# A change to a kernel

A Trainium2 kernel in raw Bass. Each change is traced through the code before it is run; then its result is given, and at the end why.

## The inputs

From the reference program:

~~~python
kernel_name = 'mk_adj_ffn_d1_adj_r2_55b7b3'
_drawn_inputs = setup_inputs
def setup_inputs(seed: int=0):
    np.random.seed(seed)
    _w = jnp.asarray
    def _rec_inputs():
        import jax
        import jax.numpy as jnp
        _gk = jax.random.key(seed)
        x = 7.22e-05 + 1 * jax.random.normal(jax.random.fold_in(_gk, 1), (1354, 512), jnp.float32)
        _a = jax.random.bernoulli(jax.random.fold_in(_gk, 2), 0.0014771, (1354, 1354))
        _a = jnp.logical_or(_a, jnp.swapaxes(_a, -1, -2))
        _a = jnp.logical_or(_a, jnp.eye(1354, dtype=bool))
        adj = _a.astype(jnp.int32)
        return (x, adj)
    x, adj = _rec_inputs()
    def _L0_gnn_setup():
        import jax, jax.numpy as jnp
        import numpy as np
        N = 4096
        F_IN = 512
        F_OUT = 512
        ALPHA = 0.2
        NEG_INF = -9000000000000000.0
        key = jax.random.key(seed)
        k0, k1, k2, k3, k4 = jax.random.split(key, 5)
        input = jax.random.normal(k0, (N, F_IN), dtype=jnp.float32)
        W = jax.random.normal(k1, (F_IN, F_OUT), dtype=jnp.float32) * np.sqrt(2.0 / (F_IN + F_OUT)).astype(np.float32)
        a1 = jax.random.normal(k2, (F_OUT, 1), dtype=jnp.float32) * 0.05
        a2 = jax.random.normal(k3, (F_OUT, 1), dtype=jnp.float32) * 0.05
        adj = jax.random.randint(k4, (N, N), 0, 2, dtype=jnp.int32)
        return {'input': input, 'adj': adj, 'W': W, 'a1': a1, 'a2': a2}
    _L0_gnn_all = _L0_gnn_setup()
    _L0_gnn_in = {k: v for k, v in _L0_gnn_all.items() if k in ('W', 'a1', 'a2')}
    del _L0_gnn_all
    def _L0_ffn_setup():
        import jax, jax.numpy as jnp
        import numpy as np
        key = jax.random.key(seed)
        ks = jax.random.split(key, 5)
        B, T, D, E = (4, 1024, 512, 8)
        inputs = jax.random.normal(ks[0], (B, T, D), dtype=jnp.float32)
        Wr = jax.random.normal(ks[1], (D, E), dtype=jnp.float32) * 0.02
        br = jnp.zeros((E,), dtype=jnp.float32)
        W1 = jax.random.normal(ks[2], (E, D, D), dtype=jnp.float32) * 0.02
        b1 = jnp.zeros((E, D), dtype=jnp.float32)
        W2 = jax.random.normal(ks[3], (E, D, D), dtype=jnp.float32) * 0.02
        b2 = jnp.zeros((E, D), dtype=jnp.float32)
        return {'inputs': inputs, 'Wr': Wr, 'br': br, 'W1': W1, 'b1': b1, 'W2': W2, 'b2': b2}
    _L0_ffn_all = _L0_ffn_setup()
    _L0_ffn_in = {k: v for k, v in _L0_ffn_all.items() if k in ('Wr', 'br', 'W1', 'b1', 'W2', 'b2')}
    del _L0_ffn_all
    return {'x': x, 'adj': adj, 'L0_gnn_W': _L0_gnn_in['W'], 'L0_gnn_a1': _L0_gnn_in['a1'], 'L0_gnn_a2': _L0_gnn_in['a2'], 'L0_ffn_Wr': _L0_ffn_in['Wr'], 'L0_ffn_br': _L0_ffn_in['br'], 'L0_ffn_W1': _L0_ffn_in['W1'], 'L0_ffn_b1': _L0_ffn_in['b1'], 'L0_ffn_W2': _L0_ffn_in['W2'], 'L0_ffn_b2': _L0_ffn_in['b2']}
def setup_inputs(seed=0):
    import zlib
    import numpy as np
    out = dict(_drawn_inputs(seed))
    spreads = {'L0_ffn_br': (0.0, 0.517), 'L0_ffn_b1': (0.0, 0.8), 'L0_ffn_b2': (0.0, 0.41)}
    factors = {'L0_ffn_Wr': 2.811, 'L0_ffn_W1': 8.0, 'L0_ffn_W2': 5.857}
    for name, (base, spread) in spreads.items():
        noise = np.random.default_rng([zlib.crc32(name.encode()), seed]).standard_normal(out[name].shape)
        drawn = base * np.exp(spread * noise) if base else spread * noise
        out[name] = jnp.asarray(drawn.astype(out[name].dtype))
    for name, factor in factors.items():
        out[name] = (out[name] * factor).astype(out[name].dtype)
    return out
~~~

## The kernel

This version passes the check below. Parts that the changes do not touch are left out, as marked.

~~~python
from contextlib import ExitStack
import concourse.bass as bass
from concourse import mybir
ALU = mybir.AluOpType
ACT = mybir.ActivationFunctionType
AX = mybir.AxisListType
F32 = mybir.dt.float32
F32R = mybir.dt.float32r
BF16 = mybir.dt.bfloat16
I32 = mybir.dt.int32
U32 = mybir.dt.uint32
P = 128
# ... lines 13 to 16 left out
def gat_moe(nc, x, adj, W, a1, a2, Wr, br, W1, b1, W2, b2, out):
    N, D = x.shape
    E = Wr.shape[1]
    KC = D // P
    NT = (N + P - 1) // P
    TAIL = N - (NT - 1) * P
    CAP = N // E - 1
# ... lines 24 to 30 stand in the diff
    BANKS3 = (0, 4, 8, NT)
    assert D == 512 and E == 8 and P < CAP <= 2 * P and CAP == 2 * HALF and NT == 11 and TAIL < P
    x1_d = nc.dram_tensor("x1_rows", [N, ROW], F32).ap()
    def rows(t):
        return TAIL if isinstance(t, int) and t == NT - 1 else P
    def there(t, n=NT):
        return not isinstance(t, int) or 0 <= t < n
    with ExitStack() as ctx:
        def sb(name, shape, dt=F32):
            return ctx.enter_context(nc.sbuf_tensor(name, shape, dt))
        def sem(name):
            return ctx.enter_context(nc.semaphore(name))
        x_all = sb("x_all", [P, NT, ROW])
        h_hi = sb("h_hi", [P, NT, D], F32R)
        h_lo = sb("h_lo", [P, NT, D], F32R)
        w_raw = sb("w_raw", [P, KC, WC])
        w_hi = sb("w_hi", [P, KC, WC], F32R)
        w_lo = sb("w_lo", [P, KC, WC], F32R)
# ... lines 49 to 51 left out
        adj_s = sb("adj_s", [P, 3, N], I32)
        wide = sb("wide", [P, 2, N])
        score2, f2b = wide[:, 0, :], wide[:, 1, :]
        prob = sb("prob", [P, 2, N])
# ... lines 56 to 58 left out
        w1_s, w2_s = w12[:, 0:2, :, :], w12[:, 2:4, :, :]
        xn = w12[:, :, :, :].rearrange("p i c n -> p (i c) n")[:, 0:NT, :]
        ident = sb("ident", [P, P])
        upto = sb("upto", [P, P], BF16)
        ones = sb("ones", [P, P], BF16)
        vecs = sb("vecs", [P, 4, D])
        a_b, wa2_b = (vecs[:, 0, :], vecs[:, 1, :]), vecs[:, 2, :]
        wr_s = sb("wr_s", [P, KC, E])
        br_b = sb("br_b", [P, E])
        b_cols = sb("b_cols", [P, 2, E * KC])
        half = sb("half", [P, 1])
        rev_e = sb("rev_e", [P, E])
        token1 = sb("token1", [P, NT])
        place1 = sb("place1", [P, CAP])
# ... lines 73 to 87 left out
        logit = sb("logit", [P, NT, E])
        lmax = sb("lmax", [P, NT])
        below = sb("below", [P, NT, E])
        first = sb("first", [P, NT, E])
        firstm = sb("firstm", [P, NT])
        expl = sb("expl", [P, NT, E])
# ... lines 94 to 109 stand in the diff
        gx_t = [prob[:, i, 0:KC * CAP].rearrange("p (c n) -> p c n", c=KC) for i in range(2)]
        hid = [adj_s[:, i, 0:KC * CAP].bitcast(F32).rearrange("p (c n) -> p c n", c=KC) for i in range(2)]
        eo_t = [adj_s[:, i, KC * CAP:2 * KC * CAP].bitcast(F32).rearrange("p (c n) -> p c n", c=KC)
# ... lines 113 to 118 stand in the diff
        banks = [ctx.enter_context(nc.psum_tensor(f"bank{i}", [P, 512], F32)) for i in range(8)]
        xt_ps = (banks[0], banks[1])
        h_ps = ((banks[2], banks[3]), (banks[4], banks[5]))
        row_ps, b_ps = (banks[6], banks[7], banks[1]), banks[0]
# ... lines 123 to 129 stand in the diff
        s_w = [sem(f"s_w{c}") for c in range(KC)]
        s_a = [sem("s_a1"), sem("s_a2")]
        s_small, s_bias = sem("s_small"), sem("s_bias")
        s_adj = [sem(f"s_adj{i}") for i in range(3)]
        s_w1 = [sem("s_w1_0"), sem("s_w1_1")]
# ... lines 135 to 143 left out
        s_row, s_f2b, s_bt, s_bc = (sem(n) for n in ("s_row", "s_f2b", "s_bt", "s_bc"))
        s_pen, s_fmax, s_zmax, s_rmax, s_off = (
            sem(n) for n in ("s_pen", "s_fmax", "s_zmax", "s_rmax", "s_off"))
        s_low, s_arg, s_prob, s_rinv = (sem(n) for n in ("s_low", "s_arg", "s_prob", "s_rinv"))
        s_pt = [sem(f"s_pt{b}") for b in range(3)]
        s_phi = [sem(f"s_phi{b}") for b in range(3)]
        s_plo = [sem(f"s_plo{b}") for b in range(3)]
        s_o, s_relu, s_x1 = sem("s_o"), sem("s_relu"), sem("s_x1")
        s_out = [sem("s_out0"), sem("s_out1")]
        s_stat2, s_mv2, s_ve2, s_rstd2, s_xn2 = (
            sem(n) for n in ("s_stat2", "s_mv2", "s_ve2", "s_rstd2", "s_xn2"))
# ... lines 155 to 167 stand in the diff
            return (t - par) * (each // 2) + each
        def after(eng, sem_, t, lag):
            if not isinstance(t, int) or t >= lag:
                eng.wait_ge(sem_, t - (lag - 1))
# ... lines 172 to 179 left out
        def sweep(eng, step, lag, ahead, n, first=2, start=None):
# ... lines 181 to 189 left out
        @block.sync
# ... lines 191 to 197 stand in the diff
                sp.dma_start(a_b[i], a.rearrange("n o -> (n o)").partition_broadcast(P)).then_inc(s_a[i], 16)
            sp.wait_ge(s_w[0], 16)
            for t in range(2, NT):
                load_x(t)
            sp.dma_start(wr_s[:, :, :], Wr.rearrange("(c p) e -> p c e", p=P)).then_inc(s_small, 16)
            sp.dma_start(br_b[:, :], br.partition_broadcast(P)).then_inc(s_small, 16)
            def load_adj(t):
                R = rows(t)
                if t >= 3:
                    sp.wait_ge(s_prob, t - 2)
                sp.dma_start(adj_s[0:R, t % 3, :], adj[t * P:t * P + R, :]).then_inc(s_adj[t % 3], 16)
            def store_out(t):
                R = rows(t)
                sp.wait_ge(s_x1, t + 1)
                sp.dma_start(out[t * P:t * P + R, :], x_all[0:R, t, 0:D]).then_inc(s_out[t % 2], 16)
            def store_x1(t):
                R = rows(t)
                sp.wait_ge(s_rstd2, t + 1)
                sp.dma_start(x1_d[t * P:t * P + R, :], x_all[0:R, t, :]).then_inc(s_out[t % 2], 16)
            def load_w1(e, par):
                v1 = W1[e, :, :] if isinstance(e, int) else W1[bass.ds(e, 1), :, :].rearrange("a k n -> (a k) n")
                after_halves(sp, s_hid, e, 2)
                sp.dma_start(w1_s[:, par, :, :], v1.rearrange("(c p) n -> p c n", p=P)).then_inc(s_w1[par], 16)
            def load_w2(e, par):
                v2 = W2[e, :, :] if isinstance(e, int) else W2[bass.ds(e, 1), :, :].rearrange("a k n -> (a k) n")
                after_halves(sp, s_eo, e, 2)
                sp.dma_start(w2_s[:, par, :, :], v2.rearrange("(c p) n -> p c n", p=P)).then_inc(s_w2[par], 16)
# ... lines 225 to 245 left out
        def _(pool):
# ... lines 247 to 288 left out
            def residual(t):
                R = rows(t)
                pool.wait_ge(s_relu, t + 1)
                pool.tensor_tensor(x_all[0:R, t, 0:D], x_all[0:R, t, 0:D], relu_s[0:R, :], ALU.add).then_inc(s_x1, 1)
            def power2(t):
# ... lines 294 to 304 stand in the diff
                                            bass.IndirectOffsetOnAxis(ap=src[0:HALF, j, e:e + 1], axis=0)
                                            ).then_inc(s_x1g[e], 16)
            def scatter_out(e):
                for j in range(2):
                    pool.wait_ge(s_fin, e * 2 + j + 1)
                    pool.indirect_dma_start(out, bass.IndirectOffsetOnAxis(ap=dest[0:HALF, j, e:e + 1], axis=0),
                                            x1_g[e][0:HALF, j, 0:D], None, bounds_check=N - 1, oob_is_err=False
# ... lines 312 to 321 stand in the diff
                if e < E:
                    pool.wait_ge(s_gt, e - 1)
                    gather_x1(e)
            for e in range(E - 2, E):
# ... lines 326 to 331 stand in the diff
            act.activation(lmax[:, 0:1], half[:, :], ACT.Identity)
            def normal(t):
                R = rows(t)
                act.wait_ge(s_x[t], 16)
# ... lines 336 to 348 left out
            def h_high(t):
                R, par = rows(t), t % 2
                act.wait_ge(s_h, t + 1)
                for j in range(2):
                    ins = act.activation(h_hi[0:R, t, j * H0:(j + 1) * H0], h_ps[par][j][0:R, 0:H0], ACT.Copy)
                ins.then_inc(s_hhi, 1)
# ... lines 355 to 443 left out
            def exps(t):
                R, par = rows(t), t % 2
                act.wait_ge(s_arg, t + 1)
                after(act, s_pt[2], t, 2)
                after(act, s_rinv, t, 2)
                act.activation(prob[0:R, par, :], arg[t % 3][0:R, :], ACT.Exp,
                               accum_out=rsum[0:R, par, :]).then_inc(s_prob, 1)
            def x2_copy(t, par):
                R = rows(t)
                act.wait_ge(s_x2t, t + 1)
                v = x2_ps[:, :].rearrange("p (c n) -> p c n", c=KC)
                act.activation(x2t[:, par, :, 0:R], v[:, :, 0:R], ACT.Copy).then_inc(s_x2, 1)
            def exp_below(b):
                t0, t1 = BATCH[b]
                act.wait_ge(s_below, b + 1)
                act.activation(expl[:, t0:t1, :], below[:, t0:t1, :], ACT.Exp).then_inc(s_expl, 1)
            low_slope(0)
            x_high(10)
            h_high(8)
            exps(0)
            h_high(9)
# ... lines 465 to 479 stand in the diff
                par = t % 2
# ... lines 481 to 484 left out
                if t + 2 < NT:
                    exps(t + 2)
                p_high(t + 1, 1 - par, 1)
# ... lines 488 to 503 stand in the diff
                ins.then_inc(s_gxt, 1)
# ... lines 505 to 512 left out
            def eo_bias_low(e, par):
                act.wait_ge(s_eo, e * 2 + 1)
                after_halves(act, s_y, e, 2)
                for c in range(KC // 2):
                    ins = act.activation(eo_t[par][:, c, :], eo_ps[0][:, c * CAP:(c + 1) * CAP],
                                         ACT.Identity, bias=b_cols[:, 1, bass.ds(e * KC + c, 1)])
                ins.then_inc(s_eol, 1)
            act.wait_ge(s_bc, 1)
            def expert(e, par):
# ... lines 522 to 536 stand in the diff
                dve.wait_ge(s_stat, t + 1)
# ... lines 538 to 603 left out
            def penalty(t):
                R = rows(t)
                adj_in(dve, t)
                dve.tensor_scalar(arg[t % 3][0:R, :], adj_s[0:R, t % 3, :], 0.0, MASKED,
                                  ALU.is_le, ALU.mult).then_inc(s_pen, 1)
# ... lines 609 to 631 left out
            def sum_inverse(t, par):
                R = rows(t)
                dve.wait_ge(s_prob, t + 1)
                after(dve, s_relu, t, 2)
                dve.reciprocal(rinv[0:R, par, :], rsum[0:R, par, :]).then_inc(s_rinv, 1)
            def p_low(t, par, b):
                R = rows(t)
                dve.wait_ge(s_phi[b], t + 1)
                k0, k1 = BANKS3[b], BANKS3[b + 1]
                v = (pt_ps if t else pt0_ps)[b][:, 0:(k1 - k0) * P].rearrange("p (k n) -> p k n", n=P)
                if b < 2:
                    dve.tensor_tensor(pt_lo[:, par, k0:k1, 0:R], v[:, :, 0:R],
                                      pt_hi[:, par, k0:k1, 0:R].bitcast(F32), ALU.subtract).then_inc(s_plo[b], 1)
                else:
                    dve.tensor_tensor(pt_lo[:, par, k0:k1 - 1, 0:R], v[:, 0:k1 - k0 - 1, 0:R],
                                      pt_hi[:, par, k0:k1 - 1, 0:R].bitcast(F32), ALU.subtract)
                    dve.tensor_tensor(pt_lo[0:TAIL, par, k1 - 1, 0:R], v[0:TAIL, k1 - k0 - 1, 0:R],
                                      pt_hi[0:TAIL, par, k1 - 1, 0:R].bitcast(F32), ALU.subtract
                                      ).then_inc(s_plo[b], 1)
# ... lines 651 to 654 left out
            def stats2(t, par):
                R = rows(t)
                dve.wait_ge(s_x1, t + 1)
                dve.bn_stats(stat2[0:R, :], x_all[0:R, t, 0:D]).then_inc(s_stat2, 1)
            def variance2(t, par):
                R = rows(t)
                hold(dve, s_stat2, t + 1)
# ... lines 662 to 677 stand in the diff
                by_e = [P, n, E]
                dve.wait_ge(s_lg, t1)
                dve.tensor_reduce(lmax[:, t0:t1], logit[:, t0:t1, :], AX.X, ALU.max).then_inc(s_lmax, 1)
# ... lines 681 to 688 left out
                dve.tensor_reduce(firstm[:, t0:t1], first[:, t0:t1, :], AX.X, ALU.max).then_inc(s_firstm, 1)
                dve.wait_ge(s_firstm, b + 1)
# ... lines 691 to 738 stand in the diff
            scores(0)
# ... lines 740 to 748 left out
            p_low(0, 0, 0)
            p_low(0, 0, 1)
# ... lines 751 to 764 stand in the diff
            dve.wait_ge(s_const, 8)
            dve.wait_ge(s_small, 32)
            for t in range(1, NT - 1):
# ... lines 768 to 777 left out
                    scores(t + 3)
# ... lines 779 to 812 stand in the diff
                                  ALU.mult).then_inc(s_scale, 1)
                dve.wait_ge(s_scale, e + 1)
                for j in range(2):
                    dve.tensor_scalar(xg[0:HALF, par, j, :], x1_g[e][0:HALF, j, 0:D], x1_g[e][0:HALF, j, D:D + 1],
                                      scale_s[0:HALF, par, j:j + 1], ALU.subtract, ALU.mult).then_inc(s_xg, 1)
            def eo_bias_high(e):
# ... lines 819 to 821 left out
                for c in range(KC // 2, KC):
                    ins = dve.tensor_scalar(eo_t[e % 2][:, c, :], eo_ps[1][:, (c % 2) * CAP:(c % 2 + 1) * CAP],
# ... lines 824 to 829 stand in the diff
                    v = x1_g[e][0:HALF, j, 0:D]
# ... lines 831 to 837 stand in the diff
                if e >= 1:
# ... lines 839 to 842 left out
        def _(pe):
# ... lines 844 to 852 stand in the diff
                if t == 0:
# ... lines 854 to 866 left out
            def h_raw(t, j):
                c0, c1 = ((0, H0), (H0, WC))[j]
# ... lines 869 to 933 left out
            def attend(t, par, b):
# ... lines 935 to 945 left out
                if b == 2:
# ... lines 947 to 961 stand in the diff
                                    start=(c == 0), stop=(c == KC - 1))
                ins.then_inc(s_logit, 1)
            def positions(b):
# ... lines 965 to 979 stand in the diff
                                    start=False, stop=(s == t1 - 2))
                ins.then_inc(s_post, 1)
            def dispatch(b):
# ... lines 983 to 999 stand in the diff
# ... lines 1000 to 1020 left out
            for j in range(2):
                ins = pe.transpose(b_ps[:, j * E * KC:(j + 1) * E * KC], b_rows[:, j, :],
# ... lines 1023 to 1057 stand in the diff
                for c in range(KC):
                    o = (c % 2) * CAP
                    for j in range(2):
# ... lines 1061 to 1068 stand in the diff
                    if f % 2 == 1:
                        ins.then_inc(done, 1)
            def first_layer(e, par):
# ... lines 1072 to 1078 stand in the diff
                after(pe, s_eol, e, 1)
                after(pe, s_eov, e, 1)
                layer(eo_ps, w2_s[:, par, :, :], hid[par], s_eo)
            def out_turn(e, par):
                after_halves(pe, s_fin, e, 1)
                for half_, done in ((0, s_eol), (1, s_eov)):
                    pe.wait_ge(done, e + 1)
                    for j in range(2):
                        for c in range(half_ * KC // 2, (half_ + 1) * KC // 2):
                            ins = pe.transpose(y_ps[j][0:HALF, c * P:(c + 1) * P],
                                               eo_t[par][:, c, j * HALF:(j + 1) * HALF],
                                               ident[:, :])
                        if half_:
                            ins.then_inc(s_y, 1)
# ... lines 1093 to 1108 stand in the diff
def kernel(**inputs):
# ... lines 1110 to 1124 left out
~~~

## The check

Each version is built for the chip and then run in the instruction-level simulator with its race detector on. The run must end, and the outputs must be finite and agree with the reference within bounds. A version can fail by a data race, a semaphore race, a deadlock, NaN or inf, wrong values, a read of memory that it has not written, or a refusal by the build. The simulator fills memory that was never written with NaN and refuses most reads of bytes that still belong to an earlier tile.

## Change 1, to the kernel above

~~~diff
--- before.py
+++ after.py
@@ -24,7 +24,8 @@
     HALF = CAP // 2
     ROW = D + 2
     NOWHERE = 5000
-    BATCH = ((0, 8), (8, NT))
+    BATCH = ((0, 8), (8, NT - 1), (NT - 1, NT))
+    EARLY = 8
     FCOL = 6
     H0 = D // 2
     WC = D + 2
@@ -94,16 +95,22 @@
         zsum = sb("zsum", [P, NT])
         gate = sb("gate", [P, NT])
         onehot = sb("onehot", [P, NT, E], BF16)
-        what = sb("what", [P, NT, E, 2])
-        posm = sb("posm", [P, NT, E])
+        what = sb("what", [P, NT, E, 3], F32R)
+        gparts = sb("gparts", [P, NT, 2], F32R)
+        posm = first
         pos = sb("pos", [P, NT])
         relu_s = w_raw[:, 0, 0:D]
-        xn2 = w_raw[:, 2:4, 0:D]
+        xn2 = (w_raw[:, 2, 0:D], w_raw[:, 3, 0:D], adj_s[:, 0, 0:D].bitcast(F32))
+        xg0 = adj_s[:, 2, 0:2 * D].bitcast(F32).rearrange("p (j n) -> p j n", j=2)
         b_rows = w_raw[0:E * KC, 1, 0:2 * P].rearrange("q (j p) -> q j p", j=2)
         dot = prob[:, 1, 0:2 * D].rearrange("p (i n) -> p i n", i=2)
         junks = [v[:, i * D:(i + 1) * D] for v in (prob[:, 0, :], prob[:, 1, :], score2, f2b) for i in range(2)]
         arg = [adj_s[:, i, :].bitcast(F32) for i in range(3)]
-        slot_is = prob[:, :, :].rearrange("p i n -> p (i n)")[:, 0:NT * CAP].rearrange("p (t n) -> p t n", t=NT)
+        slot_is = [v[:, :, :].rearrange("p c n -> p (c n)")[:, o:o + (t1 - t0) * CAP].rearrange(
+            "p (t n) -> p t n", n=CAP) for v, o, (t0, t1) in ((w_hi, 0, BATCH[0]), (w_lo, 0, BATCH[1]),
+                                                              (w_lo, 2 * CAP, BATCH[2]))]
+        place_e0 = wide[:, :, :].rearrange("p i n -> p (i n)")[:, 2 * ROW:2 * ROW + (NT - EARLY) * CAP].rearrange(
+            "p (t n) -> p t n", n=CAP)
         x1_g = [v[:, :, :].rearrange("p t n -> p (t n)")[:, i * 2 * ROW:(i + 1) * 2 * ROW].rearrange(
             "p (j n) -> p j n", j=2) for v, n in ((wide, 2), (vecs, 1), (x_all, E - 3)) for i in range(n)]
         xg = w_raw[:, :, 0:D].rearrange("p (i j) n -> p i j n", i=2)
@@ -113,6 +120,8 @@
                 for i in range(2)]
         gate_s = sb("gate_s", [P, 2, E])
         scale_s = sb("scale_s", [P, 2, 2])
+        src0 = sb("src0", [P, 2], U32)
+        gate0 = sb("gate0", [P, 2])
         emp = sb("emp", [P, 2, E])
         dest = sb("dest", [P, 2, E], U32)
         src = sb("src", [P, 2, E], U32)
@@ -123,7 +132,7 @@
         pt_ps, pt0_ps = (banks[1], banks[2], banks[3]), (banks[6], banks[7], banks[1])
         o_ps = (banks[4], banks[5])
         x2_ps, logit_ps = banks[6], banks[7]
-        pos_ps, slots_ps = (banks[0], banks[3]), (banks[1], banks[2])
+        pos_ps, slots_ps, gx0_ps = (banks[0], banks[3], banks[3]), banks[1], (banks[0], banks[5])
         gx_ps, hid_ps, eo_ps, y_ps = ((banks[0], banks[1]), (banks[2], banks[3]),
                                       (banks[4], banks[5]), (banks[6], banks[7]))
         s_x = [sem(f"s_xin{t}") for t in range(NT)]
@@ -155,13 +164,16 @@
         s_x2t, s_x2, s_logit = sem("s_x2t"), sem("s_x2"), sem("s_logit")
         s_lg, s_lmax, s_below, s_first, s_firstm, s_onehot = (
             sem(n) for n in ("s_lg", "s_lmax", "s_below", "s_first", "s_firstm", "s_onehot"))
-        s_expl, s_zsum, s_gate, s_what = (sem(n) for n in ("s_expl", "s_zsum", "s_gate", "s_what"))
+        s_expl, s_zsum, s_gate, s_ghi, s_glo, s_what = (
+            sem(n) for n in ("s_expl", "s_zsum", "s_gate", "s_ghi", "s_glo", "s_what"))
         s_post, s_posm, s_pos, s_slot, s_slots = (
             sem(n) for n in ("s_post", "s_posm", "s_pos", "s_slot", "s_slots"))
         s_src, s_gates, s_emp, s_dest, s_scale, s_xg = (
             sem(n) for n in ("s_src", "s_gates", "s_emp", "s_dest", "s_scale", "s_xg"))
         s_gt, s_gxt, s_hidv, s_eol, s_eov = (sem(n) for n in ("s_gt", "s_gxt", "s_hidv", "s_eol", "s_eov"))
         s_hid, s_eo, s_y, s_fin = (sem(n) for n in ("s_hid", "s_eo", "s_y", "s_fin"))
+        s_wrm, s_wrc, s_src0, s_gate0, s_e0, s_gx0 = (
+            sem(n) for n in ("s_wrm", "s_wrc", "s_src0", "s_gate0", "s_e0", "s_gx0"))
         s_x1g = [sem(f"s_x1g{e}") for e in range(E)]
         s_end = [sem("s_end0"), sem("s_end1")]
         def landed(t, par, each=16):
@@ -191,7 +203,8 @@
         def _(sp):
             def load_x(t):
                 R = rows(t)
-                sp.dma_start(x_all[0:R, t, 0:D], x[t * P:t * P + R, :]).then_inc(s_x[t], 16)
+                w = D if t else H0
+                sp.dma_start(x_all[0:R, t, 0:w], x[t * P:t * P + R, 0:w]).then_inc(s_x[t], 16)
             load_x(0)
             load_x(1)
             for a, i in ((a1, 0), (a2, 1)):
@@ -294,11 +307,25 @@
                 R = rows(t)
                 pool.wait_ge(s_ve2, t + 1)
                 pool.tensor_tensor(x_all[0:R, t, D + 1:D + 2], ve2[0:R, :], half[0:R, :], ALU.pow).then_inc(s_rstd2, 1)
+            def gather_early():
+                pool.wait_ge(s_out[0], landed(EARLY - 2, 0, 32))
+                pool.wait_ge(s_out[1], landed(EARLY - 1, 1, 32))
+                pool.wait_ge(s_src0, 1)
+                for j in range(2):
+                    pool.indirect_dma_start(x1_g[0][0:HALF, j, :], None, x1_d,
+                                            bass.IndirectOffsetOnAxis(ap=src0[0:HALF, j:j + 1], axis=0)
+                                            ).then_inc(s_x1g[0], 16)
             pool.wait_ge(s_const, 8)
             for t in range(NT):
                 if t < NT - 1:
                     residual(t)
+                if t == NT - 2:
+                    gather_early()
                 power2(t)
+            R = rows(NT - 1)
+            pool.wait_ge(s_rstd2, NT)
+            pool.tensor_scalar(xn2[NT - 1 - EARLY][0:R, :], x_all[0:R, NT - 1, 0:D], x_all[0:R, NT - 1, D:D + 1],
+                               x_all[0:R, NT - 1, D + 1:D + 2], ALU.subtract, ALU.mult).then_inc(s_xn2, 1)
             def gather_x1(e):
                 for j in range(2):
                     pool.indirect_dma_start(x1_g[e][0:HALF, j, :], None, x1_d,
@@ -312,10 +339,11 @@
                                             ).then_inc(s_end[e % 2], 16)
             pool.wait_ge(s_out[0], landed(10, 0, 32))
             pool.wait_ge(s_out[1], landed(9, 1, 32))
-            pool.wait_ge(s_src, 2)
+            pool.wait_ge(s_src, 1)
+            gather_x1(1)
+            pool.wait_ge(s_xg, 2)
             gather_x1(0)
-            gather_x1(1)
-            pool.wait_ge(s_dest, 2)
+            pool.wait_ge(s_dest, 1)
             for e in range(2, E + 2):
                 if e >= 4:
                     scatter_out(e - 4)
@@ -326,6 +354,7 @@
                 scatter_out(e)
         @block.scalar
         def _(act):
+            act.dma_start(x_all[:, 0, H0:D], x[0:P, H0:D]).then_inc(s_x[0], 16)
             for c in range(KC):
                 act.dma_start(w_raw[:, c, 0:D], W[c * P:(c + 1) * P, :]).then_inc(s_w[c], 16)
             act.wait_ge(s_const, 1)
@@ -465,15 +494,15 @@
             for b in range(3):
                 p_high(0, 0, b)
             low_slope(1)
+            h_high(10)
             exps(1)
-            h_high(10)
             act.wait_ge(s_bt, 1)
             act.activation(b_cols[:, :, :], b_ps[:, 0:2 * E * KC].rearrange("p (j n) -> p j n", j=2),
                            ACT.Copy).then_inc(s_bc, 1)
             low_slope(2)
             p_high(1, 1, 0)
+            exps(2)
             p_high(1, 1, 1)
-            exps(2)
             p_high(1, 1, 2)
             low_slope(3)
             for t in range(1, NT - 1):
@@ -488,16 +517,21 @@
                 if t + 3 < NT:
                     low_slope(t + 3)
                 p_high(t + 1, 1 - par, 2)
+            exp_below(0)
+            x2_copy(NT - 3, 0)
             relu_out(NT - 2, 1)
-            x2_copy(NT - 3, 0)
-            exp_below(0)
             x2_copy(NT - 2, 1)
+            exp_below(1)
             relu_out(NT - 1, 0)
             x2_copy(NT - 1, 0)
-            exp_below(1)
+            exp_below(2)
             def gx_copy(e, par):
                 act.wait_ge(s_gt, e + 1)
                 after_halves(act, s_hid, e, 2)
+                if isinstance(e, int) and e == 0:
+                    act.activation(gx_t[0][:, 0:2, :], gx0_ps[0][:, 0:2 * CAP].rearrange("p (c n) -> p c n", c=2),
+                                   ACT.Copy).then_inc(s_gxt, 1)
+                    return
                 for j in range(2):
                     ins = act.activation(gx_t[par][:, 2 * j:2 * j + 2, :],
                                          gx_ps[j][:, 0:2 * CAP].rearrange("p (c n) -> p c n", c=2), ACT.Copy)
@@ -522,15 +556,17 @@
                 if there(e, E):
                     hid_relu(e, par)
                 if there(e + 1, E):
+                    if isinstance(e, int) and e == 0:
+                        eo_bias_low(e, par)
                     gx_copy(e + 1, 1 - par)
-                if there(e, E):
+                if there(e, E) and not (isinstance(e, int) and e == 0):
                     eo_bias_low(e, par)
             sweep(act, expert, 0, 1, E)
         @block.vector
         def _(dve):
             def spread(t):
                 R = rows(t)
-                dve.wait_ge(s_x[t], 16)
+                dve.wait_ge(s_x[t], 16 if t else 32)
                 dve.bn_stats(stat[0:R, t, :], x_all[0:R, t, 0:D]).then_inc(s_stat, 1)
             def moments(t):
                 R = rows(t)
@@ -662,16 +698,21 @@
                 dve.bn_aggr(x_all[0:R, t, D:D + 2], stat2[0:R, :]).then_inc(s_mv2, 1)
                 dve.wait_ge(s_mv2, t + 1)
                 dve.tensor_scalar(ve2[0:R, :], x_all[0:R, t, D + 1:D + 2], EPS, None, ALU.add).then_inc(s_ve2, 1)
-            def normal2(t, par):
+            def normal2(t):
                 R = rows(t)
                 dve.wait_ge(s_rstd2, t + 1)
-                after(dve, s_x2t, t, 2)
-                dve.tensor_scalar(xn2[0:R, par, :], x_all[0:R, t, 0:D], x_all[0:R, t, D:D + 1],
+                dve.tensor_scalar(xn2[t - EARLY][0:R, :], x_all[0:R, t, 0:D], x_all[0:R, t, D:D + 1],
                                   x_all[0:R, t, D + 1:D + 2], ALU.subtract, ALU.mult).then_inc(s_xn2, 1)
             def biased(t):
                 R = rows(t)
                 dve.wait_ge(s_logit, t + 1)
-                dve.tensor_tensor(logit[0:R, t, :], logit_ps[0:R, 0:E], br_b[0:R, :], ALU.add).then_inc(s_lg, 1)
+                dve.wait_ge(s_rstd2, t + 1)
+                dve.scalar_tensor_tensor(logit[0:R, t, :], logit_ps[0:R, 0:E], x_all[0:R, t, D + 1:D + 2], br_b[0:R, :],
+                                         ALU.mult, ALU.add).then_inc(s_lg, 1)
+            def wr_center():
+                dve.wait_ge(s_wrm, 1)
+                dve.scalar_tensor_tensor(wr_s[:, :, :], logit_ps[:, 0:E].unsqueeze(1).broadcast_to([P, KC, E]), 2.0 / D,
+                                         wr_s[:, :, :], ALU.mult, ALU.add).then_inc(s_wrc, 1)
             def choose(b):
                 t0, t1 = BATCH[b]
                 n = t1 - t0
@@ -691,48 +732,84 @@
                 dve.tensor_tensor(onehot[:, t0:t1, :], rev_e[:, :].unsqueeze(1).broadcast_to(by_e),
                                   firstm[:, t0:t1].unsqueeze(2).broadcast_to(by_e), ALU.is_equal
                                   ).then_inc(s_onehot, 1)
+            def gates(b):
+                t0, t1 = BATCH[b]
+                dve.wait_ge(s_expl, b + 1)
+                dve.tensor_reduce(zsum[:, t0:t1], expl[:, t0:t1, :], AX.X, ALU.add).then_inc(s_zsum, 1)
+                dve.wait_ge(s_zsum, b + 1)
+                dve.reciprocal(gate[:, t0:t1], zsum[:, t0:t1]).then_inc(s_gate, 1)
             def token_and_gate(b):
                 t0, t1 = BATCH[b]
-                by_e = [P, t1 - t0, E]
-                dve.wait_ge(s_expl, b + 1)
-                dve.tensor_reduce(zsum[:, t0:t1], expl[:, t0:t1, :], AX.X, ALU.add).then_inc(s_zsum, 1)
+                n = t1 - t0
+                by_e = [P, n, E]
                 dve.wait_ge(s_onehot, b + 1)
                 dve.tensor_tensor(what[:, t0:t1, :, 0], onehot[:, t0:t1, :],
                                   token1[:, t0:t1].unsqueeze(2).broadcast_to(by_e), ALU.mult)
-                dve.wait_ge(s_zsum, b + 1)
-                dve.reciprocal(gate[:, t0:t1], zsum[:, t0:t1]).then_inc(s_gate, 1)
                 dve.wait_ge(s_gate, b + 1)
-                dve.tensor_tensor(what[:, t0:t1, :, 1], onehot[:, t0:t1, :],
-                                  gate[:, t0:t1].unsqueeze(2).broadcast_to(by_e), ALU.mult).then_inc(s_what, 1)
-            def places(b):
+                dve.tensor_copy(gparts[:, t0:t1, 0], gate[:, t0:t1]).then_inc(s_ghi, 1)
+                dve.wait_ge(s_ghi, b + 1)
+                dve.tensor_tensor(gparts[:, t0:t1, 1], gate[:, t0:t1], gparts[:, t0:t1, 0].bitcast(F32),
+                                  ALU.subtract).then_inc(s_glo, 1)
+                dve.wait_ge(s_glo, b + 1)
+                for k in range(2):
+                    ins = dve.tensor_tensor(what[:, t0:t1, :, 1 + k], onehot[:, t0:t1, :],
+                                            gparts[:, t0:t1, k].bitcast(F32).unsqueeze(2).broadcast_to(by_e), ALU.mult)
+                ins.then_inc(s_what, 1)
+            def ranks(b):
                 t0, t1 = BATCH[b]
                 n = t1 - t0
                 dve.wait_ge(s_post, b + 1)
                 dve.tensor_tensor(posm[:, t0:t1, :], pos_ps[b][:, 0:n * E].rearrange("p (t e) -> p t e", t=n),
                                   onehot[:, t0:t1, :], ALU.mult).then_inc(s_posm, 1)
+            def places(b):
+                t0, t1 = BATCH[b]
+                n = t1 - t0
                 dve.wait_ge(s_posm, b + 1)
                 dve.tensor_reduce(pos[:, t0:t1], posm[:, t0:t1, :], AX.X, ALU.add).then_inc(s_pos, 1)
-                dve.wait_ge(s_pt[2], NT)
                 dve.wait_ge(s_pos, b + 1)
-                dve.tensor_tensor(slot_is[:, t0:t1, :], place1[:, :].unsqueeze(1).broadcast_to([P, n, CAP]),
+                dve.tensor_tensor(slot_is[b][:, :, :], place1[:, :].unsqueeze(1).broadcast_to([P, n, CAP]),
                                   pos[:, t0:t1].unsqueeze(2).broadcast_to([P, n, CAP]), ALU.is_equal
                                   ).then_inc(s_slot, 1)
+            def places_first(b, t):
+                dve.wait_ge(s_posm, b + 1)
+                dve.wait_ge(s_gate, b + 1)
+                dve.tensor_scalar(place_e0[:, t - EARLY, :], place1[:, :], posm[:, t, 0:1], gate[:, t:t + 1],
+                                  ALU.is_equal, ALU.mult).then_inc(s_e0, 1)
+            slot_sums = slots_ps[0:HALF, 0:2 * E * 3].rearrange("p (j e k) -> p j e k", j=2, k=3)
+            def sources_early():
+                dve.wait_ge(s_slots, 1)
+                dve.tensor_scalar(src0[0:HALF, :], slot_sums[:, :, 0, 0], 1.0, -1.0, ALU.max, ALU.add).then_inc(s_src0, 1)
+                dve.tensor_copy(gate0[0:HALF, :], slot_sums[:, :, 0, 1]).then_inc(s_gate0, 1)
+                dve.wait_ge(s_gate0, 1)
+                dve.tensor_tensor(gate0[0:HALF, :], slot_sums[:, :, 0, 2], gate0[0:HALF, :], ALU.add).then_inc(s_gate0, 1)
             def sources():
-                token = [slots_ps[j][0:HALF, 0:2 * E].rearrange("p (e k) -> p e k", k=2)[:, :, 0] for j in range(2)]
-                gates = [slots_ps[j][0:HALF, 0:2 * E].rearrange("p (e k) -> p e k", k=2)[:, :, 1] for j in range(2)]
+                token = slot_sums[:, :, :, 0]
+                dve.wait_ge(s_slots, 2)
+                dve.tensor_scalar(src[0:HALF, :, :], token, 1.0, -1.0, ALU.max, ALU.add).then_inc(s_src, 1)
+                dve.tensor_scalar(emp[0:HALF, :, :], token, 1.0, float(NOWHERE), ALU.is_lt, ALU.mult).then_inc(s_emp, 1)
+                dve.tensor_copy(gate_s[0:HALF, :, :], slot_sums[:, :, :, 1]).then_inc(s_gates, 1)
+                dve.wait_ge(s_emp, 1)
+                dve.scalar_tensor_tensor(dest[0:HALF, :, :], token, -1.0, emp[0:HALF, :, :], ALU.add,
+                                         ALU.max).then_inc(s_dest, 1)
+                dve.wait_ge(s_gates, 1)
+                dve.tensor_tensor(gate_s[0:HALF, :, :], slot_sums[:, :, :, 2], gate_s[0:HALF, :, :], ALU.add
+                                  ).then_inc(s_gates, 1)
+            def prepare_first():
+                dve.wait_ge(s_x1g[0], 32)
+                dve.wait_ge(s_gate0, 2)
+                dve.tensor_tensor(scale_s[0:HALF, 0, :], x1_g[0][0:HALF, :, D + 1], gate0[0:HALF, :],
+                                  ALU.mult).then_inc(s_scale, 1)
+                dve.wait_ge(s_scale, 1)
                 for j in range(2):
-                    dve.wait_ge(s_slots, j + 1)
-                    dve.tensor_scalar(src[0:HALF, j, :], token[j], 1.0, -1.0, ALU.max, ALU.add).then_inc(s_src, 1)
-                for j in range(2):
-                    dve.tensor_copy(gate_s[0:HALF, j, :], gates[j]).then_inc(s_gates, 1)
-                    dve.tensor_scalar(emp[0:HALF, j, :], token[j], 1.0, float(NOWHERE), ALU.is_lt,
-                                      ALU.mult).then_inc(s_emp, 1)
-                for j in range(2):
-                    dve.wait_ge(s_emp, j + 1)
-                    dve.scalar_tensor_tensor(dest[0:HALF, j, :], token[j], -1.0, emp[0:HALF, j, :], ALU.add,
-                                             ALU.max).then_inc(s_dest, 1)
+                    dve.tensor_scalar(xg0[0:HALF, j, :], x1_g[0][0:HALF, j, 0:D], x1_g[0][0:HALF, j, D:D + 1],
+                                      scale_s[0:HALF, 0, j:j + 1], ALU.subtract, ALU.mult).then_inc(s_xg, 1)
+            def gx_copy_first():
+                dve.wait_ge(s_gt, 1)
+                dve.tensor_copy(gx_t[0][:, 2:4, :], gx0_ps[1][:, 0:2 * CAP].rearrange("p (c n) -> p c n", c=2)
+                                ).then_inc(s_gx0, 1)
             penalty(0)
             penalty(1)
+            penalty(2)
             x_low(8)
             h_low(6)
             dve.wait_ge(s_f2b, 3)
@@ -751,14 +828,14 @@
             p_low(0, 0, 2)
             argument(1)
             h_low(10)
-            sum_inverse(0, 0)
-            penalty(2)
             scores(2)
             offsets(2)
+            sum_inverse(0, 0)
+            wr_center()
             p_low(1, 1, 0)
-            p_low(1, 1, 1)
             argument(2)
             sum_inverse(1, 1)
+            p_low(1, 1, 1)
             penalty(3)
             scores(3)
             offsets(3)
@@ -779,34 +856,50 @@
                 variance2(t - 1, 1 - par)
                 if t + 3 < NT:
                     offsets(t + 3)
+                if t == NT - 2:
+                    biased(t - 2)
+                    choose(0)
                 p_low(t + 1, 1 - par, 1)
-                normal2(t - 1, 1 - par)
-                if t >= 2:
+                if 2 <= t < NT - 2:
                     biased(t - 2)
+            gates(0)
+            token_and_gate(0)
+            ranks(0)
+            places(0)
             p_low(NT - 1, 0, 2)
-            choose(0)
+            normal2(NT - 3)
+            sources_early()
             biased(NT - 3)
             stats2(NT - 2, 1)
             variance2(NT - 2, 1)
-            normal2(NT - 2, 1)
-            places(0)
-            token_and_gate(0)
+            normal2(NT - 2)
+            prepare_first()
             biased(NT - 2)
+            choose(1)
+            gates(1)
+            token_and_gate(1)
             residual(NT - 1)
+            ranks(1)
+            places_first(1, NT - 3)
             stats2(NT - 1, 0)
             variance2(NT - 1, 0)
-            normal2(NT - 1, 0)
+            places_first(1, NT - 2)
             biased(NT - 1)
-            choose(1)
-            token_and_gate(1)
+            choose(2)
+            gates(2)
+            ranks(2)
+            places_first(2, NT - 1)
             places(1)
+            places(2)
+            gx_copy_first()
+            token_and_gate(2)
             sources()
             def prepare(e):
                 par = e % 2
                 dve.wait_ge(s_x1g[e], 32)
-                if e == 0:
+                if e == 1:
                     dve.wait_ge(s_gates, 2)
-                    dve.wait_ge(s_bt, 1)
+                    dve.wait_ge(s_gt, 1)
                 if e >= 2:
                     dve.wait_ge(s_gt, e - 1)
                 dve.tensor_tensor(scale_s[0:HALF, par, :], x1_g[e][0:HALF, :, D + 1], gate_s[0:HALF, :, e],
@@ -824,6 +917,8 @@
                                             b_cols[:, 1, e * KC + c:e * KC + c + 1], None, ALU.add)
                 ins.then_inc(s_eov, 1)
             def final(e):
+                if e == 0:
+                    dve.wait_ge(s_x1g[0], 64)
                 for j in range(2):
                     dve.wait_ge(s_y, e * 2 + j + 1)
                     dve.wait_ge(s_xg, e * 2 + j + 1)
@@ -831,7 +926,6 @@
                     dve.scalar_tensor_tensor(v, y_ps[j][0:HALF, :], gate_s[0:HALF, j, e:e + 1], v,
                                              ALU.mult, ALU.add).then_inc(s_fin, 1)
             dve.wait_ge(s_bc, 1)
-            prepare(0)
             for e in range(E + 1):
                 if e + 1 < E:
                     prepare(e + 1)
@@ -844,9 +938,9 @@
             pe.wait_ge(s_const, 2)
             def spin(n):
                 for _ in range(n):
-                    pe.matmul(y_ps[1][:, :], ones[:, :], ones[:, :].unsqueeze(1).broadcast_to([P, 4, P]),
+                    pe.matmul(hid_ps[0][:, :], ones[:, :], ones[:, :].unsqueeze(1).broadcast_to([P, 4, P]),
                               start=True, stop=True)
-            spin(10)
+            spin(14)
             pe.wait_ge(s_const, 3)
             def x_turn(t):
                 R, par = rows(t), t % 2
@@ -947,15 +1041,17 @@
                     ins.then_inc(s_o, 1)
             def x2_turn(t, par):
                 R = rows(t)
-                pe.wait_ge(s_xn2, t + 1)
+                pe.wait_ge(s_x1, t + 1)
                 after(pe, s_x2, t, 1)
                 for c in range(KC):
-                    ins = pe.transpose(x2_ps[:, c * P:c * P + R], xn2[0:R, par, c * P:(c + 1) * P],
+                    ins = pe.transpose(x2_ps[:, c * P:c * P + R], x_all[0:R, t, c * P:(c + 1) * P],
                                        ident[0:R, 0:R])
                 ins.then_inc(s_x2t, 1)
             def logits(t, par):
                 R = rows(t)
                 pe.wait_ge(s_x2, t + 1)
+                if t == 0:
+                    pe.wait_ge(s_wrc, 1)
                 after(pe, s_lg, t, 1)
                 for c in range(KC):
                     ins = pe.matmul(logit_ps[0:R, 0:E], x2t[:, par, c, 0:R], wr_s[:, c, :],
@@ -965,15 +1061,13 @@
                 t0, t1 = BATCH[b]
                 o = pos_ps[b][:, 0:(t1 - t0) * E]
                 pe.wait_ge(s_onehot, b + 1)
-                if b > 0:
-                    for s in range(t0):
-                        pe.matmul(o, ones[:, :], onehot[:, s, :].unsqueeze(1).broadcast_to([P, t1 - t0, E]),
-                                  start=(s == 0), stop=False)
-                full = t1 if rows(t1 - 1) == P else t1 - 1
-                ins = pe.matmul(o[:, 0:(full - t0) * E], upto[:, :], onehot[:, t0:full, :], start=(b == 0), stop=False)
-                if full < t1:
-                    pe.matmul(o[:, (full - t0) * E:], upto[0:TAIL, :], onehot[0:TAIL, full, :], start=False,
-                              stop=False)
+                if b == 1:
+                    pe.wait_ge(s_plo[2], NT)
+                for s in range(t0):
+                    pe.matmul(o, ones[:, :], onehot[:, s, :].unsqueeze(1).broadcast_to([P, t1 - t0, E]),
+                              start=(s == 0), stop=False)
+                R = rows(t1 - 1)
+                ins = pe.matmul(o, upto[0:R, :], onehot[0:R, t0:t1, :], start=(t0 == 0), stop=(t1 - t0 == 1))
                 for s in range(t0, t1 - 1):
                     ins = pe.matmul(o[:, (s + 1 - t0) * E:], ones[:, :],
                                     onehot[:, s, :].unsqueeze(1).broadcast_to([P, t1 - 1 - s, E]),
@@ -983,17 +1077,45 @@
                 t0, t1 = BATCH[b]
                 if b == 0:
                     pe.wait_ge(s_plo[0], NT)
-                    pe.wait_ge(s_plo[1], NT)
+                elif b == 1:
+                    pe.wait_ge(s_gate0, 2)
                 pe.wait_ge(s_what, b + 1)
                 pe.wait_ge(s_slot, b + 1)
-                for j in range(2):
-                    for t in range(t0, t1):
-                        R = rows(t)
-                        ins = pe.matmul(slots_ps[j][0:HALF, 0:2 * E], slot_is[0:R, t, j * HALF:(j + 1) * HALF],
+                for t in range(t0, t1):
+                    R = rows(t)
+                    for j in range(2):
+                        ins = pe.matmul(slots_ps[0:HALF, j * E * 3:(j + 1) * E * 3],
+                                        slot_is[b][0:R, t - t0, j * HALF:(j + 1) * HALF],
                                         what[0:R, t, :, :].rearrange("p e k -> p (e k)"),
-                                        start=(t == 0), stop=(t == NT - 1))
-                    if t1 == NT:
-                        ins.then_inc(s_slots, 1)
+                                        start=(t == 0 and j == 0), stop=(b != 1 and t == t1 - 1 and j == 1))
+                if b != 1:
+                    ins.then_inc(s_slots, 1)
+            def wr_mean():
+                pe.wait_ge(s_small, 32)
+                pe.wait_ge(s_plo[1], 1)
+                for c in range(KC):
+                    ins = pe.matmul(logit_ps[:, 0:E], half[:, :].broadcast_to([P, P]), wr_s[:, c, :],
+                                    start=(c == 0), stop=(c == KC - 1))
+                ins.then_inc(s_wrm, 1)
+            def turn_first():
+                pe.wait_ge(s_xg, 2)
+                pe.wait_ge(s_relu, NT - 1)
+                for c in range(KC):
+                    o = (c % 2) * CAP
+                    for j in range(2):
+                        pe.matmul(gx0_ps[c // 2][:, o + j * HALF:o + (j + 1) * HALF],
+                                  xg0[0:HALF, j, c * P:(c + 1) * P], ident[0:HALF, 0:HALF],
+                                  start=(c % 2 == 0 and j == 0), stop=False)
+            def late_first(t, c0, c1):
+                R = rows(t)
+                pe.wait_ge(s_xn2, t - EARLY + 1)
+                pe.wait_ge(s_e0, t - EARLY + 1)
+                for c in range(c0, c1):
+                    o = (c % 2) * CAP
+                    ins = pe.matmul(gx0_ps[c // 2][:, o:o + CAP], xn2[t - EARLY][0:R, c * P:(c + 1) * P],
+                                    place_e0[0:R, t - EARLY, :], start=False, stop=(t == NT - 1 and c % 2 == 1))
+                if t == NT - 1 and c1 == KC:
+                    ins.then_inc(s_gt, 1)
             x_turn(0)
             h_raw(0, 0)
             x_turn(1)
@@ -1023,35 +1145,49 @@
                                    ident[0:E * KC, 0:E * KC])
             ins.then_inc(s_bt, 1)
             attend(0, 0, 0)
+            wr_mean()
             attend(0, 0, 1)
             for b in range(3):
                 p_turn(1, 1, b)
             attend(0, 0, 2)
             pe.wait_ge(s_const, 8)
-            pe.wait_ge(s_small, 32)
-            for t in range(1, NT - 1):
+            attend(1, 1, 0)
+            p_turn(2, 0, 0)
+            p_turn(2, 0, 1)
+            attend(1, 1, 1)
+            p_turn(2, 0, 2)
+            attend(1, 1, 2)
+            x2_turn(0, 0)
+            for t in range(2, NT - 1):
                 par = t % 2
                 p_turn(t + 1, 1 - par, 0)
                 attend(t, par, 0)
-                if t >= 2:
-                    logits(t - 2, par)
+                logits(t - 2, par)
                 p_turn(t + 1, 1 - par, 1)
                 attend(t, par, 1)
+                if t == NT - 2:
+                    positions(0)
                 p_turn(t + 1, 1 - par, 2)
                 attend(t, par, 2)
                 x2_turn(t - 1, 1 - par)
+            dispatch(0)
+            logits(NT - 3, 0)
             attend(NT - 1, 0, 0)
-            logits(NT - 3, 0)
+            x2_turn(NT - 2, 1)
             attend(NT - 1, 0, 1)
-            positions(0)
-            x2_turn(NT - 2, 1)
+            logits(NT - 2, 1)
             attend(NT - 1, 0, 2)
-            logits(NT - 2, 1)
-            dispatch(0)
+            positions(1)
+            turn_first()
             x2_turn(NT - 1, 0)
+            late_first(NT - 3, 0, 2)
             logits(NT - 1, 0)
-            positions(1)
-            dispatch(1)
+            late_first(NT - 3, 2, KC)
+            late_first(NT - 2, 0, 2)
+            positions(2)
+            late_first(NT - 2, 2, KC)
+            late_first(NT - 1, 0, KC)
+            spin(3)
             def in_turn(e, par):
                 pe.wait_ge(s_xg, e * 2 + 2)
                 after(pe, s_gxt, e, 1)
@@ -1061,8 +1197,8 @@
                         ins = pe.transpose(gx_ps[c // 2][:, o + j * HALF:o + (j + 1) * HALF],
                                            xg[0:HALF, par, j, c * P:(c + 1) * P], ident[0:HALF, 0:HALF])
                 ins.then_inc(s_gt, 1)
-            def layer(ps, w, v, done):
-                for f in range(KC):
+            def layer(ps, w, v, done, f0=0, f1=KC):
+                for f in range(f0, f1):
                     for c in range(KC):
                         ins = pe.matmul(ps[f // 2][:, (f % 2) * CAP:(f % 2 + 1) * CAP],
                                         w[:, c, f * P:(f + 1) * P], v[:, c, :], start=(c == 0), stop=(c == KC - 1))
@@ -1072,7 +1208,14 @@
                 pe.wait_ge(s_w1[par], landed(e, par))
                 pe.wait_ge(s_gxt, e + 1)
                 after(pe, s_hidv, e, 1)
-                layer(hid_ps, w1_s[:, par, :, :], gx_t[par], s_hid)
+                if isinstance(e, int) and e == 0:
+                    pe.wait_ge(s_gx0, 1)
+                    layer(hid_ps, w1_s[:, par, :, :], gx_t[par], s_hid, 0, KC // 2)
+                    dispatch(1)
+                    dispatch(2)
+                    layer(hid_ps, w1_s[:, par, :, :], gx_t[par], s_hid, KC // 2, KC)
+                else:
+                    layer(hid_ps, w1_s[:, par, :, :], gx_t[par], s_hid)
             def second_layer(e, par):
                 pe.wait_ge(s_w2[par], landed(e, par))
                 pe.wait_ge(s_hidv, e + 1)
@@ -1093,16 +1236,14 @@
             def expert(e, par):
                 if there(e, E):
                     first_layer(e, par)
-                if there(e + 1, E):
+                if there(e + 1, E) and not (isinstance(e, int) and e == 0):
                     in_turn(e + 1, 1 - par)
                 if there(e - 1, E):
                     out_turn(e - 1, 1 - par)
                 if there(e, E):
                     second_layer(e, par)
-            pe.wait_ge(s_lg, NT)
-            spin(24)
-            in_turn(0, 0)
-            spin(4)
+                if isinstance(e, int) and e == 0:
+                    in_turn(1, 1)
             sweep(pe, expert, 1, 1, E, start=0)
 _INS = ["x", "adj", "L0_gnn_W", "L0_gnn_a1", "L0_gnn_a2", "L0_ffn_Wr", "L0_ffn_br", "L0_ffn_W1",
         "L0_ffn_b1", "L0_ffn_W2", "L0_ffn_b2"]
~~~

### Trace

1. The diff, hunk by hunk.
- `BATCH` becomes (0,8), (8,10), (10,11), with `EARLY = 8`.
- `what` has three F32R fields, and `gparts` is new. `posm` aliases `first`.
- `xn2` moves to w_raw rows 2 and 3 and adj_s slot 0. `xg0` is in adj_s slot 2, `slot_is` in w_hi/w_lo, `place_e0` in `wide`.
- New: `src0`, `gate0`. Banks: pos 0,3,3; slots 1; gx0 0 and 5.
- New semaphores: s_ghi, s_glo, s_wrm, s_wrc, s_src0, s_gate0, s_e0, s_gx0.
- Tile 0 of x is loaded in halves by SP and ACT.
- Pool: `gather_early`, the last `xn2`, and expert 0 gathered twice.
- ACT: reordered tail, and half of the first gx copy.
- DVE: centred router weights, split `ranks`/`places`, `places_first`, `prepare_first`.
- PE: transposes raw x1; `wr_mean`, `turn_first`, `late_first`; dispatches 1 and 2 sit inside the first layer.

2. Sizes. N=1354, CAP=168, HALF=84, TAIL=74. w_hi holds 4*514=2056 elements and batch 0 needs 8*168=1344. w_lo needs 336+168=504. `place_e0` spans 1028..1532 of 2708. `xg0` needs 1024 of 1354. Added storage is small: `what` grows by 352 bytes per partition and `gparts` adds 88, while the old 352-byte `posm` disappears. All views fit.

3. Tile 0 load. SP and ACT each add 16 to s_x[0]. `spread` waits `16 if t else 32`, but ACT's `normal` still has `act.wait_ge(s_x[t], 16)`. Can ACT read a half that has not landed? For tile 0 either DMA could complete a 16, so such a wait would not establish the whole row; the calls of `normal` are left out, so whether ACT runs it for tile 0 is not visible. Statistics need `bn_stats` after 32, and normalisation needs those statistics. The rest of `normal` is left out, so its statistics wait is not visible. The data would be safe through that dependency. If `normal` does run for tile 0, the threshold itself stays a risk.

4. Router algebra. `half` is the exponent in `ve2 ^ half`, which yields rstd, so it is -0.5. `wr_mean` gives -0.5 times the column sum, and factor 2/512 turns it into minus the mean. `biased` multiplies by rstd, so raw x1 against centred weights equals normalised x1 against Wr. Bank 7 was pt0_ps[1], and `pe.wait_ge(s_plo[1], 1)` covers its read. `logits(0)` waits s_wrc, after the DVE has read bank 7 and rewritten wr_s. `biased` has one PSUM tensor input and an SBUF pointer scalar, which is legal.

5. Positions. Batch 0: `upto` starts all 64 columns, then s=0..6 adds, with stop at 6. Batch 1: s=0..7 broadcasts over 16 columns, then upto, then s=8 with stop. Batch 2: s=0..9, then `upto[0:74]` with stop. Can batch 2 overwrite bank 3 before `ranks(1)` reads it? It waits s_onehot 3, and `choose(2)` follows the s_posm 2 wait in `places_first(1, ...)`. Batch 1 waits s_plo[2] 11, so the old transpose in bank 3 has been read.

6. Slot sums. For t=0, j=0 `first_mm` clears bank 1; j=1 finds clear bits and overwrites. The Trainium skill's PSUM page describes exactly this idiom for disjoint columns. Later t of dispatch 0 adds. Does an intervening start touch bank 1? Between the dispatches PE uses banks 0,5 (gx0), 2 (spin and first layer), 3, 4, 6 and 7. None is 1. Batch 1 waits s_gate0 2, after the early reads. Tokens need eleven significant bits, and the gate is carried as high plus low; the Trainium skill does not give F32R's exact rounding, but the low part repairs the gate.

7. Tail deadlock check. At t=9 PE does logits(7), and DVE does biased(7) and choose(0), which lets positions(0) run. p_turn(10,2) follows, ACT reaches exp_below(0), and DVE finishes gates, ranks and places. dispatch(0) gives s_slots 1 and sources_early gives s_src0. Pool has already done residual(9), so it gathers and then runs power2(9). DVE's normal2(9) and prepare_first can proceed. logits(9) precedes choose(1), exp_below(1) precedes relu_out(10), and attend(10,2) precedes positions(1). residual(10) allows x2_turn(10), logits(10) and choose(2). No cycle appears.

8. Early gather. `landed(6,0,32)` is 96+32=128, and `landed(7,1,32)` is also 128: four tiles times two stores each. Could stores of tile 8 fill the 128 while tile 6 is in flight? Pool has completed power2(8), so their input conditions can be met. The SP loop that issues the stores is left out; whether it waits for the older tile of that parity cannot be seen. Indices come from tiles 0..7, rows 0..1023, and an empty slot becomes row 0. Concurrent stores of tiles 8..10 hit rows 1024 upward. Values are disjoint if the counts are clean.

9. Expert 0 contributions. An early empty slot has gate0=0, hence scale 0 and xg0=0. Late tokens add xn2 times (place match times gate), so each occupied slot has one contributor. turn_first waits s_xg 2 and s_relu 10; bank 5 was tile 9's output, read by relu 10. Bank 0's positions were read before prepare_first. Starts are at c even, j=0; all other columns find clear bits. Both banks are closed by late_first(10).

10. s_xn2 has two incrementers. DVE makes 1 and 2. Pool makes 3 after s_rstd2 11, which depends on variance2(10), behind both normal2 calls in DVE's FIFO. PE waits 1, 2, 3 unambiguously. xn2[2] overlays adj slot 0, last used by tile 9, whose exponentials feed the relu Pool already awaited.

11. Overlays. x1_g[1] spans 1028..2056 of `wide` and covers place_e0. Its gather needs s_src, hence s_slots 2, hence dispatch(2), after every late_first on PE; matmuls complete in order. prepare(1) overwrites w_raw rows 2 and 3 and waits s_gt 1, after their last read. hid[0] covers xn2[2] but follows the first layer.

12. First expert. Both gx copies wait s_gt 1; PE waits s_gxt 1 and s_gx0 1. It computes bank 2, then dispatches, then bank 3. DVE issues gx_copy_first before token_and_gate(2), so dispatch(2) can be met. ACT does eo_bias_low(0) before gx_copy(1), matching PE's second_layer(0) before in_turn(1). in_turn(1) rewrites bank 1 after s_xg 4, which follows all of `sources`.

13. Repeated gather 0. `pool.wait_ge(s_xg, 2)` puts it after prepare_first's reads and after the 32 wait, so the first 32 cannot be mixed with the second. `final(0)` waits 64. s_scale runs 1 for expert 0 and 2 for expert 1, agreeing with e+1.

14. Weighing. The printed SBUF buffers and tail order close. Semaphore ambiguity remains: the 16 left in `normal`, if it runs for tile 0, against two 16s, and the intermediate s_out counts behind left-out SP lines. Neither is shown to release wrong data. The riskiest new access is early x1_g[0], closed as far as visible by the two 128 waits and s_src0. A pass is more likely than not, with a semaphore race the main alternative.

Verdict before the run: it passes the check (chance of passing: 62 in 100).

### Result

The version failed with a semaphore race.

~~~text
SemaphoreRace: Pool (I-321) waits for semaphore $174 s_out0 >= 128, which can be met by SP (I-108) (incremented it to 80), SP (I-112) (incremented it to 96), SP (I-118) (incremented it to 112), SP (I-120) (incremented it to 128) and also by SP (I-118) (incremented it to 112), SP (I-120) (incremented it to 128), SP (I-126) (incremented it to 144), SP (I-128) (incremented it to 160): on hardware the wait may pass after either.
~~~

## Why change 1 failed

Another version passed the same check. Against the failing version (the hunks that bear on the fault; 6 others are left out):

~~~diff
--- before.py
+++ after.py
@@ -158,7 +159,7 @@
         s_phi = [sem(f"s_phi{b}") for b in range(3)]
         s_plo = [sem(f"s_plo{b}") for b in range(3)]
         s_o, s_relu, s_x1 = sem("s_o"), sem("s_relu"), sem("s_x1")
-        s_out = [sem("s_out0"), sem("s_out1")]
+        s_out, s_rows = sem("s_out"), [sem("s_rows0"), sem("s_rows1")]
         s_stat2, s_mv2, s_ve2, s_rstd2, s_xn2 = (
             sem(n) for n in ("s_stat2", "s_mv2", "s_ve2", "s_rstd2", "s_xn2"))
         s_x2t, s_x2, s_logit = sem("s_x2t"), sem("s_x2"), sem("s_logit")
@@ -222,11 +223,11 @@
             def store_out(t):
                 R = rows(t)
                 sp.wait_ge(s_x1, t + 1)
-                sp.dma_start(out[t * P:t * P + R, :], x_all[0:R, t, 0:D]).then_inc(s_out[t % 2], 16)
+                sp.dma_start(out[t * P:t * P + R, :], x_all[0:R, t, 0:D]).then_inc(s_out, 16)
             def store_x1(t):
                 R = rows(t)
                 sp.wait_ge(s_rstd2, t + 1)
-                sp.dma_start(x1_d[t * P:t * P + R, :], x_all[0:R, t, :]).then_inc(s_out[t % 2], 16)
+                sp.dma_start(x1_d[t * P:t * P + R, :], x_all[0:R, t, :]).then_inc(s_rows[t // EARLY], 16)
             def load_w1(e, par):
                 v1 = W1[e, :, :] if isinstance(e, int) else W1[bass.ds(e, 1), :, :].rearrange("a k n -> (a k) n")
                 after_halves(sp, s_hid, e, 2)
@@ -308,11 +309,10 @@
                 pool.wait_ge(s_ve2, t + 1)
                 pool.tensor_tensor(x_all[0:R, t, D + 1:D + 2], ve2[0:R, :], half[0:R, :], ALU.pow).then_inc(s_rstd2, 1)
             def gather_early():
-                pool.wait_ge(s_out[0], landed(EARLY - 2, 0, 32))
-                pool.wait_ge(s_out[1], landed(EARLY - 1, 1, 32))
+                pool.wait_ge(s_rows[0], 16 * EARLY)
                 pool.wait_ge(s_src0, 1)
                 for j in range(2):
-                    pool.indirect_dma_start(x1_g[0][0:HALF, j, :], None, x1_d,
+                    pool.indirect_dma_start(x1_g[0][0:HALF, j, :], None, x1_d[0:EARLY * P, :],
                                             bass.IndirectOffsetOnAxis(ap=src0[0:HALF, j:j + 1], axis=0)
                                             ).then_inc(s_x1g[0], 16)
             pool.wait_ge(s_const, 8)
@@ -337,8 +337,8 @@
                     pool.indirect_dma_start(out, bass.IndirectOffsetOnAxis(ap=dest[0:HALF, j, e:e + 1], axis=0),
                                             x1_g[e][0:HALF, j, 0:D], None, bounds_check=N - 1, oob_is_err=False
                                             ).then_inc(s_end[e % 2], 16)
-            pool.wait_ge(s_out[0], landed(10, 0, 32))
-            pool.wait_ge(s_out[1], landed(9, 1, 32))
+            pool.wait_ge(s_out, 16 * NT)
+            pool.wait_ge(s_rows[1], 16 * (NT - EARLY))
             pool.wait_ge(s_src, 1)
             gather_x1(1)
             pool.wait_ge(s_xg, 2)
~~~

The early gather waits at an intermediate count of a semaphore that later DMAs also increment. In the failing version both `store_out` and `store_x1` end in `.then_inc(s_out[t % 2], 16)`, so each tile adds 32 on its parity. `landed(EARLY - 2, 0, 32)` is 6*16+32 = 128, meant as tiles 0, 2, 4 and 6. `gather_early` runs after Pool's `power2(8)`, so both stores of tile 8 may be in flight or finished. From 64, the increments to 80, 96, 112 and 128 make 128. If the first two are late, those listed as 144 and 160 also make 128. By the arithmetic, I-108/I-112 are likely tile 4's stores and I-126/I-128 tile 8's.

The original kernel waited for `landed(10, 0, 32)` = 192 and `landed(9, 1, 32)` = 160, the full totals, which no other set can meet.

The repair puts row stores on `s_rows[t // EARLY]` and waits for 16*8 = 128, 16*3 = 48, and 16*11 = 176 on `s_out`: each is the whole count. That is a cure.

The rule is in the message, and the Trainium skill's DMA page supports it: completion is not FIFO, and DMAs sharing a semaphore can fill each other's count. A chip could gather rows of `x1_d` that have not landed (not run).

The trace in hindsight. Step 8 asked the right question, whether tile 8's stores could fill the 128, and even noted that `power2(8)` was done. It then left the matter to the SP loop, and step 14 held that neither ambiguity was "shown to release wrong data". The printed code was enough to weigh it. `store_out` and `store_x1` wait only for `s_x1` and `s_rstd2`, never for an older store. The target of 128 lies below the final 192, while the older waits before the main gathers, which the change keeps, ask for full totals. Step 14's claim that the early gather was "closed as far as visible by the two 128 waits" is false: those waits do not show that tiles 0 to 7 have landed.

On `s_out[1]` the target is also 128 of 160, and `store_out(9)` can run once `residual(9)` is done, so that wait has the same likely weakness.

Step 3's suspicion, `act.wait_ge(s_x[t], 16)` against two increments on `s_x[0]`, is not what the message reports. No printed hunk of the repair touches it, and six hunks are left out, so this comparison does not settle it.

To carry over. When a change adds an earlier wait on a semaphore shared by several DMAs, check whether the target is the total of all increments that can have been issued by then, leaving out those ordered after the counted ones; if a later DMA that is not ordered after the counted ones can be in flight, the count does not identify which transfers landed.
